# A change to a kernel

A Trainium2 kernel in raw Bass. Each change is traced through the code before it is run; then its result is given, and at the end why.

## The inputs

From the reference program:

~~~python
kernel_name = 'mk_decoder_postln_d1_seqx_r8_016e7c'
~~~

The reference program's inputs, by name, type and shape:

~~~text
x: float32 [16, 128, 256]
ctx_2048: float32 [16, 128, 256]
L0_attn_Wq: float32 [2048, 256]
L0_attn_Wk: float32 [2048, 256]
L0_attn_Wv: float32 [2048, 256]
L0_attn_Wa: float32 [2048, 256]
L0_attn_ba: float32 [2048]
L0_attn_Wb: float32 [16, 256]
L0_attn_bb: float32 [16]
L0_attn_Wg: float32 [2048, 256]
L0_attn_Wo: float32 [256, 2048]
L0_attn_qc_w: float32 [2048, 1, 4]
L0_attn_qc_b: float32 [2048]
L0_attn_kc_w: float32 [2048, 1, 4]
L0_attn_kc_b: float32 [2048]
L0_attn_vc_w: float32 [2048, 1, 4]
L0_attn_vc_b: float32 [2048]
L0_attn_ln_g: float32 [128]
L0_attn_ln_b: float32 [128]
L0_xattn_ssm_kernel: float32 [16, 256]
L0_xattn_D: float32 [16]
L0_ffn_gate_weight: float32 [64, 256]
L0_ffn_Wg: float32 [64, 176, 256]
L0_ffn_Wu: float32 [64, 176, 256]
L0_ffn_Wd: float32 [64, 256, 176]
L0_ffn_Sg: float32 [352, 256]
L0_ffn_Su: float32 [352, 256]
L0_ffn_Sd: float32 [256, 352]
~~~

## The kernel

This version passes the check below. Parts that the changes do not touch are left out, as marked.

~~~python
from contextlib import ExitStack
import concourse.bass as bass
import numpy as np
from concourse import mybir
FP32 = mybir.dt.float32
INT32 = mybir.dt.int32
UINT32 = mybir.dt.uint32
ALU = mybir.AluOpType
ACT = mybir.ActivationFunctionType
AXIS_X = mybir.AxisListType.X
P = 128
B, T, D = 16, 128, 256
H, DH = 16, 128
KT = D // P
TOK = B * T
TAPS = 4
EPS = 1e-5
DMA = 16
C = 16
NCHUNK = T // C
HK, HD2 = 16, 8
E, M, TOPK, GROUPS, TOPG, CAP = 64, 176, 6, 8, 3, 96
MS = 352
# ... lines 24 to 36 stand in the diff
    KINDS = 3
    UNITS = NQ * KINDS
    K_SCALE, Q_SCALE = 1.0 / DH, float(DH) ** -0.5
    with ExitStack() as ctx:
        m = Pool(nc, ctx)
        x_sb = m.sb("p1_x", [P, KT, TOK])
        head_sb = [m.sb(f"p1_w{i}", [P, KT * 4 * P + KINDS * (TAPS + 1)]) for i in range(2)]
# ... lines 44 to 50 left out
        ident = m.sb("p1_ident", [P, P])
# ... lines 52 to 58 left out
        bv = [m.sb(f"p1_bv{i}", [P, QB, P]) for i in range(2)]
        dec = [m.sb(f"p1_dec{i}", [P, QB, P]) for i in range(2)]
# ... lines 61 to 81 left out
        gram_out, bv_out, a_out = ([m.sem(f"p1_{n}_out{i}") for i in range(2)] for n in ("gram", "bv", "a"))
        block = ctx.enter_context(nc.Block())
        @block.sync
        def _(sp):
# ... lines 86 to 93 left out
            with sp.Fori(0, H // 2) as hp:
                for j in range(2):
                    h = hp * 2 + j
                    for n in range(NQ):
                        i = n % 2
                        at = hp * (2 * NQ) + j * NQ + n + 1
# ... lines 100 to 202 left out
        def _(act):
# ... lines 204 to 209 left out
            def first_tap(hp, j, u):
# ... lines 211 to 218 left out
                nc.scalar.activation(y[u % 4][:], ps_proj[u % 4][:], ACT.Identity,
                                     bias=par[j][:, kind, TAPS:TAPS + 1],
                                     scale=par[j][:, kind, TAPS - 1:TAPS]).then_inc(y_init, 1)
            def sigmoid(hp, j, u):
                at = hp * (2 * UNITS) + j * UNITS + u
# ... lines 224 to 226 left out
                else:
                    act.wait_ge(silu_done, hp * (2 * UNITS))
                nc.scalar.activation(sig[u % 2][:], y[u % 4][:], ACT.Sigmoid).then_inc(sig_done, 1)
            def copies(hp, j, n):
                at = hp * (2 * NQ) + j * NQ + n
                i = n % 2
                act.wait_ge(a_out[i], hp * (NQ * DMA) + (j * NQ + n) // 2 * DMA)
                act.wait_ge(a_done, at + 1)
                nc.scalar.activation(dec[i][:], ps_a[:], ACT.Sigmoid).then_inc(a_cp, 1)
                act.wait_ge(gram_out[i], hp * (NQ * DMA) + (j * NQ + n) // 2 * DMA)
                act.wait_ge(gram_done, at + 1)
                for half, scale, done in ((0, K_SCALE, gram_k_cp), (1, Q_SCALE, gram_q_cp)):
                    nc.scalar.activation(gram[i][:, :, :, half, :],
                                         ps_gram[:, :, half * T:(half + 1) * T].rearrange("p b (c s) -> p b c s", c=NCHUNK),
                                         ACT.Copy, scale=scale).then_inc(done, 1)
# ... lines 242 to 252 left out
        def _(dve):
            dve.wait_ge(beta_sig, 2)
            with dve.Fori(0, H // 2) as hp:
                for j in range(2):
                    h = hp * 2 + j
                    def conv(u):
                        kind = u % KINDS
                        at = hp * (2 * UNITS) + j * UNITS + u
                        dve.wait_ge(y_init, at + 1)
                        yv = y[u % 4][:].rearrange("p (b t) -> p b t", b=QB)
                        pv = ps_proj[u % 4][:].rearrange("p (b t) -> p b t", b=QB)
                        for s in range(1, TAPS):
                            if s > 1:
                                dve.wait_ge(tap, at * 2 + s - 1)
                            nc.vector.scalar_tensor_tensor(
                                out=yv[:, :, s:], in0=pv[:, :, 0:T - s],
                                scalar=par[j][:, kind, TAPS - 1 - s:TAPS - s],
                                in1=yv[:, :, s:], op0=ALU.mult, op1=ALU.add).then_inc(
# ... lines 271 to 273 left out
                    for n in range(NQ):
                        for kind in range(KINDS):
                            if n + 1 < NQ:
                                conv((n + 1) * KINDS + kind)
                        at = hp * (2 * NQ) + j * NQ + n
                        dve.wait_ge(gram_done, at + 1)
                        dve.wait_ge(bv_out[n % 2], hp * (NQ * DMA) + (j * NQ + n) // 2 * DMA)
                        for b in range(QB):
                            last = nc.vector.tensor_scalar(
# ... lines 283 to 337 stand in the diff
                    count[0] += 1
                    ins.then_inc(step_done, 1)
                    return count[0]
# ... lines 341 to 491 stand in the diff
    def done(self, ins):
        ins.then_inc(self.sem, 1)
        self.n += 1
        return self.n
    def after(self, n):
        self.eng.wait_ge(self.sem, self.base + n)
def moments(nc, st, stats, mean, var, tmp, width):
    me, ce, mo, co = (stats[:, :, i] for i in (1, 2, 4, 5))
    diff = st.done(nc.vector.tensor_tensor(out=tmp, in0=me, in1=mo, op=ALU.subtract))
    total = st.done(nc.vector.tensor_tensor(out=mean, in0=me, in1=mo, op=ALU.add))
    m2 = st.done(nc.vector.tensor_tensor(out=var, in0=ce, in1=co, op=ALU.add))
    st.after(diff)
    square = st.done(nc.vector.scalar_tensor_tensor(out=tmp, in0=tmp, scalar=0.25, in1=tmp, op0=ALU.mult, op1=ALU.mult))
    st.after(total)
    half = st.done(nc.vector.tensor_scalar(mean, mean, 0.5, None, ALU.mult))
    st.after(m2)
    scaled = st.done(nc.vector.tensor_scalar(var, var, 1.0 / width, EPS, ALU.mult, ALU.add))
    st.after(max(square, half, scaled))
    st.after(st.done(nc.vector.tensor_tensor(out=var, in0=var, in1=tmp, op=ALU.add)))
MOMENT_STEPS = 7
def attention_out(nc, x, xT, o_dram, wgT, woT, ln_g, ln_b, x1_dram, x1T_dram):
# ... lines 513 to 515 left out
    with ExitStack() as ctx:
# ... lines 517 to 521 left out
        ident = m.sb("p3_ident", [P, P])
# ... lines 523 to 525 left out
        on = [m.sb(f"p3_on{b}", [T, H, DH]) for b in range(PB)]
# ... lines 527 to 538 left out
        ps_t = [m.ps(f"p3_ps_t{i}", [DH, 4, T]) for i in range(2)]
        ps_o = [m.ps(f"p3_ps_o{b}", [T, 2 * D]) for b in range(PB)]
        ps_x = [m.ps(f"p3_ps_x{b}", [P, 4, T]) for b in range(PB)]
# ... lines 542 to 549 left out
        turned, affine = m.sem("p3_turned"), m.sem("p3_affine")
# ... lines 551 to 556 left out
        block = ctx.enter_context(nc.Block())
        STEPS = PB * (H + MOMENT_STEPS + H - 1) + PB * 2 + MOMENT_STEPS
# ... lines 559 to 700 left out
        ident = m.sb("p4_ident", [P, P])
# ... lines 702 to 723 left out
        block = ctx.enter_context(nc.Block())
# ... lines 725 to 845 left out
        def _(act):
            with act.Fori(0, B // 2) as p:
                row = act.snap(p * 2)
                for b in range(2):
                    act.wait_ge(x2_ready, p * 2 + b + 1)
                    act.dma_start(x2_dram[bass.ds(row + b, 1)].rearrange("a t n -> (a t) n"), x2[b][:]).then_inc(x2_out[b], DMA)
                for b in range(2):
                    act.wait_ge(x2t_out[b], p * DMA)
                    act.wait_ge(x2_turned, p * 2 + b + 1)
                    nc.scalar.copy(x2t[b][:].rearrange("p k t -> p (k t)"), ps_y[2 + b][:, 0, 0:D]).then_inc(x2t_cp, 1)
                    act.wait_ge(x2t_cp, p * 2 + b + 1)
                    act.dma_start(x2T_dram[:, bass.ds(row * T + b * T, T)].rearrange("(k q) t -> q k t", q=P),
                                  x2t[b][:]).then_inc(x2t_out[b], DMA)
def experts(nc, x2_dram, x2T_dram, gwT, sguT, sdT, wguT, wdT, buf_dram, eo_dram, out):
    NT = TOK // P
# ... lines 861 to 864 left out
    with ExitStack() as outer:
        m = Pool(nc, outer)
        acc = m.sb("p5_acc", [P, NT, D])
# ... lines 868 to 912 left out
            def _(sp):
                sp.dma_start(gw[:], gwT.rearrange("(k p) e -> p k e", p=P)).then_inc(r_in, DMA)
                sp.dma_start(xT[:], x2T_dram.rearrange("(k p) t -> p k t", p=P)).then_inc(r_in, DMA)
                sp.dma_start(sgu[:], sguT).then_inc(s_in, DMA)
                sp.dma_start(sd[:], sdT).then_inc(s_in, DMA)
                sp.dma_start(acc[:], x2_dram.rearrange("b t n -> t b n")).then_inc(x_in, DMA)
                sp.wait_ge(zero_made, 1)
                sp.dma_start(buf_dram.rearrange("(a p r) n -> p a (r n)", p=P, r=8),
                             zeros[:].unsqueeze(1).broadcast_to([P, SLOTS // (8 * P), 8 * D])).then_inc(zeroed, DMA)
                sp.wait_ge(zeroed, DMA)
# ... lines 923 to 1074 left out
        with ExitStack() as ctx:
            m = Pool(nc, ctx)
            NB = 4
# ... lines 1078 to 1096 left out
            def _(sp):
                with sp.Fori(0, E // NB) as q:
                    e0 = sp.snap(q * NB)
                    for i in range(NB):
                        sp.wait_ge(down_mm, q * NB)
                        sp.dma_start(wgu[i][:].rearrange("p k h m -> p (k h m)"), wguT[bass.ds(e0 + i, 1)]
                                     .rearrange("a p x -> (a p) x")).then_inc(w_in[i], DMA)
                        sp.dma_start(wd[i][:].rearrange("p h n -> p (h n)"), wdT[bass.ds(e0 + i, 1)]
                                     .rearrange("a p x -> (a p) x")).then_inc(w_in[i], DMA)
            @block.gpsimd
            def _(pool):
                nc.gpsimd.memset(ident[:], 0.0).then_inc(made, 1)
                pool.wait_ge(made, 1)
                nc.gpsimd.affine_select(out=ident[:], in_=ident[:], compare_op=ALU.not_equal, fill=1.0, base=0,
                                        pattern=[[-1, P]], channel_multiplier=1).then_inc(made, 1)
                with pool.Fori(0, E // NB) as q:
                    r0 = pool.snap(q * (NB * CAP))
                    for i in range(NB):
                        pool.wait_ge(x_turned, q * NB)
                        pool.dma_start(xe[i][:], buf_dram[bass.ds(r0 + i * CAP, CAP), :]).then_inc(x_in[i], DMA)
# ... lines 1117 to 1153 left out
            def _(act):
                with act.Fori(0, E // NB) as q:
                    r0 = act.snap(q * (NB * CAP))
                    def store(i):
                        act.wait_ge(y_out[i], q * DMA)
                        act.wait_ge(down_mm, q * NB + i + 1)
                        nc.scalar.copy(yo[i][:], ps_y[i % 2][0:CAP, 0, :]).then_inc(y_cp, 1)
                        act.wait_ge(y_cp, q * NB + i + 1)
                        act.dma_start(eo_dram[bass.ds(r0 + i * CAP, CAP), :], yo[i][:]).then_inc(y_out[i], DMA)
                    for i in range(NB):
                        act.wait_ge(up_mm, q * NB + i + 1)
                        nc.scalar.activation(sg[i][:].rearrange("p h c -> p (h c)"), ps_e[i][:, 0, 0:2 * CAP],
                                             ACT.Sigmoid).then_inc(sig_done, 1)
                        if i >= 1:
                            store(i - 1)
                    store(NB - 1)
                for i in range(NB):
                    act.wait_ge(y_out[i], DMA * E // NB)
# ... lines 1172 to 1186 left out
        with ExitStack() as ctx:
# ... lines 1188 to 1202 left out
            def _(pool):
# ... lines 1204 to 1208 left out
                for i in range(NT):
                    if i >= NG:
                        pool.wait_ge(summed, i - NG + 1)
                    for k in range(TOPK):
                        nc.gpsimd.indirect_dma_start(
                            out=got[i % NG][:, k, :], out_offset=None, in_=eo_dram,
                            in_offset=bass.IndirectOffsetOnAxis(ap=slot_i[:, k, i:i + 1], axis=0)).then_inc(fetched[i % NG], DMA)
# ... lines 1216 to 1219 left out
            def _(dve):
                n_row = 2 * (1 + TOPK) + MOMENT_STEPS
                with dve.Fori(0, NT // NG) as q:
                    st = Steps(dve, steps, q * (2 * n_row))
                    for p in range(NG // 2):
# ... lines 1225 to 1232 left out
                        for k in range(TOPK):
                            for b, (y, sh, g) in enumerate(pair):
                                if k:
                                    st.after(last[b])
                                ins = nc.vector.scalar_tensor_tensor(
# ... lines 1238 to 1240 left out
                        for b, (y, sh, g) in enumerate(pair):
                            st.after(last[b])
                            dve.wait_ge(y_ready, q * NG + 2 * p)
                            nc.vector.tensor_tensor(out=ysum[b][:], in0=y, in1=sh, op=ALU.add).then_inc(summed, 1)
                        for b, (y, sh, g) in enumerate(pair):
                            dve.wait_ge(summed, q * NG + g + 1)
                            done = st.done(nc.vector.bn_stats(out=rstats[:, b, :], in_=ysum[b][:]))
                        st.after(done)
                        moments(nc, st, rstats[:], rm[:], rr[:], rt[:], D)
                        dve.sem_inc(row_var, 1)
                        dve.wait_ge(row_rstd, q * (NG // 2) + p + 1)
                        for b, (y, sh, g) in enumerate(pair):
                            dve.wait_ge(y_out[b], q * (NG // 2 * DMA) + p * DMA)
                            nc.vector.tensor_scalar(yf[b][:], ysum[b][:], rm[:, b:b + 1], rr[:, b:b + 1], ALU.subtract,
                                                    ALU.mult).then_inc(y_ready, 1)
                    assert st.n == 2 * n_row, (st.n, n_row)
            @block.sync
            def _(sp):
                with sp.Fori(0, NT // 2) as p:
                    row = sp.snap(p * 2)
                    for b in range(2):
                        sp.wait_ge(y_ready, p * 2 + b + 1)
                        sp.dma_start(out[bass.ds(row + b, 1)].rearrange("a t n -> (a t) n"), yf[b][:]).then_inc(y_out[b], DMA)
                for b in range(2):
                    sp.wait_ge(y_out[b], DMA * NT // 2)
INPUTS = ("x", "xT", "w_heads", "ba", "wbT", "bb_col", "bb_row", "wgT", "woT", "ln_g", "ln_b", "ctxR", "kpad", "dcol",
          "gwT", "sguT", "sdT", "wguT", "wdT")
def decoder_layer(nc, i, out):
    def scratch(name, *shape):
# ... lines 1270 to 1276 stand in the diff
    projections(nc, i["xT"], i["w_heads"], i["ba"], i["wbT"], i["bb_col"], i["bb_row"], a, bv, gram, beta)
    recurrence(nc, a, bv, gram, beta, hist, o)
    attention_out(nc, i["x"], i["xT"], o, i["wgT"], i["woT"], i["ln_g"], i["ln_b"], x1, x1T)
    long_conv(nc, i["ctxR"], i["kpad"], i["dcol"], x1, x1T, scratch("filters", HK, 3 * P), x2, x2T)
    experts(nc, x2, x2T, i["gwT"], i["sguT"], i["sdT"], i["wguT"], i["wdT"],
            scratch("expert_in", SLOTS, D), scratch("expert_out", SLOTS, D), out)
def host_layout(i):
# ... lines 1284 to 1290 left out
    ctx = np.asarray(i["ctx_2048"]).reshape(B, P, KT, P)[:, :, :, ::-1].transpose(3, 2, 0, 1)
# ... lines 1292 to 1316 left out
~~~

## The check

Each version is built for the chip and then run in the instruction-level simulator with its race detector on. The run must end, and the outputs must be finite and agree with the reference within bounds. A version can fail by a data race, a semaphore race, a deadlock, NaN or inf, wrong values, a read of memory that it has not written, or a refusal by the build. The simulator fills memory that was never written with NaN and refuses most reads of bytes that still belong to an earlier tile.

## Change 1, to the kernel above

~~~diff
--- before.py
+++ after.py
@@ -24,13 +24,21 @@
 SLOTS = E * CAP
 class Pool:
     def __init__(self, nc, ctx):
-        self.nc, self.ctx = nc, ctx
+        self.nc, self.ctx, self.sems = nc, ctx, []
     def sb(self, name, shape, dt=FP32):
         return self.ctx.enter_context(self.nc.sbuf_tensor(name, shape, dt))
     def ps(self, name, shape):
         return self.ctx.enter_context(self.nc.psum_tensor(name, shape, FP32))
     def sem(self, name):
-        return self.ctx.enter_context(self.nc.semaphore(name))
+        self.sems.append(self.ctx.enter_context(self.nc.semaphore(name)))
+        return self.sems[-1]
+def clear(nc, sems):
+    numbers = sorted(s.num for s in sems)
+    assert numbers == list(range(numbers[0], numbers[-1] + 1))
+    with nc.Block() as block:
+        @block.sync
+        def _(sp):
+            sp.sem_clear(range(numbers[0], numbers[-1] + 1))
 def projections(nc, xT, w_heads, ba, wbT, bb_col, bb_row, a_dram, bv_dram, gram_dram, beta_dram):
     QB = 4
     NQ = B // QB
@@ -283,55 +291,108 @@
                                 bv[n % 2][:, b, :], ps_v[:, b, :],
                                 beta_t[:, n * QB + b, bass.ds(h, 1)], None, ALU.mult)
                         last.then_inc(bv_cp, 1)
+        used = m.sems
+    clear(nc, used)
 def recurrence(nc, a_dram, bv_dram, gram_dram, beta_dram, hist_dram, o_dram):
     GR = 2
     BG = B // GR
-    HU = H // 2
-    UNITS = BG * 2
+    HU = H // 4
+    UB = H // HU
+    UNITS = BG * UB
+    NTURN = 8
+    HALF = C // 2
     OLD = T - 2 * C
-    SPANS = ((0, 2, C), (2, 4, 3 * C), (4, NCHUNK - 1, OLD))
+    ROUNDS = NCHUNK - 1
+    DROWS = 2 * C
+    PIECE = 2 * C
+    LEAVES = GR * NCHUNK
+    ORDER = ((0, 3, 12, 10, 3), (3, ROUNDS, 14, 8, 4))
     with ExitStack() as ctx:
         m = Pool(nc, ctx)
         hist = [m.sb(f"p2_hist{g}", [P, OLD, DH]) for g in range(GR)]
         zo = [m.sb(f"p2_zo{g}", [P, 2, C, DH]) for g in range(GR)]
-        dec = [m.sb(f"p2_dec{g}", [P, C, DH]) for g in range(GR)]
-        bv = [m.sb(f"p2_bv{g}", [P, C, DH]) for g in range(GR)]
+        dec = [m.sb(f"p2_dec{half}", [P, HALF, DH]) for half in range(2)]
         gd = [m.sb(f"p2_gd{g}", [P, C, 2 * C]) for g in range(GR)]
         beta = [m.sb(f"p2_beta{g}", [P, C]) for g in range(GR)]
         w = [m.sb(f"p2_w{g}", [P, C + 1, DH]) for g in range(GR)]
-        turned = [m.sb(f"p2_turned{i}", [C + OLD, HU, DH]) for i in range(2)]
-        gcol = [m.sb(f"p2_gcol{i}", [C + OLD, HU, 2 * C]) for i in range(2)]
+        pp = m.sb("p2_pp", [P, HALF, DH])
+        turned = [m.sb(f"p2_turned{i}", [C + OLD, HU, DH]) for i in range(NTURN)]
+        gcol = [m.sb(f"p2_gcol{i}", [C + OLD, HU, 2 * C]) for i in range(NTURN)]
         z_turn = m.sb("p2_z_turn", [DH, P, 2 * C])
+        x_o = m.sb("p2_x_o", [P, 4, DH])
         ident = m.sb("p2_ident", [P, P])
+        NDZ, NDO, DU = 2, 2, 4
+        diag_z = [m.sb(f"p2_diag_z{i}", [P, DU, P]) for i in range(NDZ)]
+        diag_o = [m.sb(f"p2_diag_o{i}", [P, DU, P]) for i in range(NDO)]
         ps_z = [m.ps(f"p2_ps_z{i}", [DH, H, 2 * C]) for i in range(2)]
-        ps_t = [m.ps(f"p2_ps_t{i}", [P, 4, DH]) for i in range(4)]
+        ps_t = [m.ps(f"p2_ps_t{i}", [P, 4, DH]) for i in range(2)]
+        ps_x = [m.ps(f"p2_ps_x{i}", [P, 4, DH]) for i in range(4)]
+        Z_FILLS = ((0, 1), (1, 2), (2, 4), (4, 6), (6, 8))
+        O_FILLS = ((0, 4), (4, 8))
+        FILLS = len(Z_FILLS) + len(O_FILLS)
+        O_BANK = 1
+        DUNITS = HALF * HALF // DU
         zo_zero = m.sem("p2_zo_zero")
         cleared = m.sem("p2_cleared")
-        leaf_in = [m.sem(f"p2_leaf_in{g}") for g in range(GR)]
+        lo_in = m.sem("p2_lo_in")
+        hi_in = m.sem("p2_hi_in")
+        bv_in = [m.sem(f"p2_bv_in{g}") for g in range(GR)]
+        gd_in = [m.sem(f"p2_gd_in{g}") for g in range(GR)]
         step_done = m.sem("p2_step_done")
-        leaf_done = [m.sem(f"p2_leaf_done{g}") for g in range(GR)]
+        half_done = m.sem("p2_half_done")
+        leaf_done = m.sem("p2_leaf_done")
+        diag_z_made = m.sem("p2_diag_z_made")
+        diag_o_made = m.sem("p2_diag_o_made")
+        diag_z_used = m.sem("p2_diag_z_used")
+        diag_o_used = m.sem("p2_diag_o_used")
+        x_done = m.sem("p2_x_done")
+        x_z_read = m.sem("p2_x_z_read")
+        o_copied = m.sem("p2_o_copied")
+        o_scaled = m.sem("p2_o_scaled")
+        o_final = m.sem("p2_o_final")
         o_out = [m.sem(f"p2_o_out{g}") for g in range(GR)]
         hist_done = [m.sem(f"p2_hist_done{g}") for g in range(GR)]
+        first_rows = [m.sem(f"p2_first_rows{g}") for g in range(GR)]
         kept = [m.sem(f"p2_kept{g}") for g in range(GR)]
-        turned_in = [m.sem(f"p2_turned_in{i}") for i in range(2)]
+        turned_in = [m.sem(f"p2_turned_in{i}") for i in range(NTURN)]
         mm_done = m.sem("p2_mm_done")
+        u_saved = [m.sem(f"p2_u_saved{g}") for g in range(GR)]
         hist_saved = [m.sem(f"p2_hist_saved{g}") for g in range(GR)]
         z_cp = m.sem("p2_z_cp")
         t_done = m.sem("p2_t_done")
         t_cp = m.sem("p2_t_cp")
         zo_ready = [m.sem(f"p2_zo_ready{g}") for g in range(GR)]
+        TD = 2
+        TB = 2 * C // 4
+        FREE = 1
+        with nc.Block() as start:
+            @start.sync
+            def _(sp):
+                for sem in (*zo_ready, o_final, mm_done, z_cp, t_done, t_cp):
+                    sp.sem_inc(sem, FREE)
+                sp.sem_inc(diag_o_used, NDO)
         block = ctx.enter_context(nc.Block())
-        NLOAD = 4
-        TD = 3
-        TB = 2 * C // 4
-        STEPS = sum(1 + s for s in range(1, C)) + sum(2 + s for s in range(C)) + 2 * C
-        def seq_rows(dram, g, c):
-            return dram[g * BG:(g + 1) * BG, :, bass.ds(c * C, C), :].rearrange("b h t i -> (b h) t i")
+        TRI = HALF * (HALF + 1) // 2
+        STEPS = ((HALF - 1) + (TRI - HALF) + HALF + TRI + 2 * HALF
+                 + 2 + len(Z_FILLS)
+                 + (HALF - 1) + (TRI - HALF) + HALF + TRI + 3 * HALF - 1 + 1)
+        def pieces(c):
+            return [(r, min(PIECE, c * C - r)) for r in range(DROWS, c * C, PIECE)]
+        def carried(c):
+            return sum(len(pieces(before)) for before in range(c))
+        def seq_rows(dram, g, t0, n):
+            return dram[g * BG:(g + 1) * BG, :, bass.ds(t0, n), :].rearrange("b h t i -> (b h) t i")
+        def o_share(g):
+            return zo[g][:, 0, 1 + HALF:5 + HALF, :], x_o[:]
+        def following(c, g):
+            return (c, g + 1) if g + 1 < GR else (c + 1, 0)
         @block.vector
         def _(dve):
             for g in range(GR):
                 nc.vector.memset(zo[g][:], 0.0).then_inc(zo_zero, 1)
-            def chunk(c, g):
+                nc.vector.memset(hist[g][:, 0:DROWS], 0.0).then_inc(zo_zero, 1)
+            def leaf(c, g):
+                at = c * GR + g
                 base = c * (GR * STEPS) + g * STEPS
                 count = [0]
                 def done(ins):
@@ -341,151 +402,334 @@
                 def after(n):
                     if n:
                         dve.wait_ge(step_done, base + n)
-                dve.wait_ge(leaf_in[g], c * (NLOAD * DMA) + NLOAD * DMA)
-                dve.wait_ge(zo_ready[g], c)
-                dve.wait_ge(kept[g], c)
-                dve.wait_ge(zo_zero, GR)
+                def mul(out, in0, in1):
+                    return done(nc.vector.tensor_tensor(out=out, in0=in0, in1=in1, op=ALU.mult))
+                def add_scaled(acc, row, scalar):
+                    return done(nc.vector.scalar_tensor_tensor(out=acc, in0=row, scalar=scalar, in1=acc,
+                                                               op0=ALU.mult, op1=ALU.add))
+                def take_u(s):
+                    return done(nc.vector.scalar_tensor_tensor(
+                        out=w[g][:, 1 + s, :], in0=zo[g][:, 0, s, :], scalar=beta[g][:, s:s + 1],
+                        in1=w[g][:, 1 + s, :], op0=ALU.mult, op1=ALU.subtract, reverse1=True))
+                dve.wait_ge(lo_in, c * (GR * DMA) + (g + 1) * DMA)
+                dve.wait_ge(bv_in[g], c * DMA + DMA)
+                dve.wait_ge(gd_in[g], c * (2 * DMA) + 2 * DMA)
+                dve.wait_ge(zo_ready[g], c + FREE)
+                dve.wait_ge(zo_zero, 2 * GR)
                 w_at = z_at = o_at = u_at = 0
-                for s in range(C + 1):
+                for s in range(HALF + 1):
+                    if s == HALF:
+                        after(w_at)
+                        dve.sem_inc(half_done, 1)
                     for r in range(-1, s):
-                        if 0 < s < C:
+                        if 0 < s < HALF:
                             after(max(z_at, w_at))
                             if r < 0:
-                                z_at = done(nc.vector.tensor_tensor(out=zo[g][:, 0, s, :], in0=zo[g][:, 0, s, :],
-                                                                    in1=w[g][:, 0, :], op=ALU.mult))
+                                z_at = mul(zo[g][:, 0, s, :], zo[g][:, 0, s, :], w[g][:, 0, :])
                             else:
-                                z_at = done(nc.vector.scalar_tensor_tensor(
-                                    out=zo[g][:, 0, s, :], in0=w[g][:, 1 + r, :], scalar=gd[g][:, r, s:s + 1],
-                                    in1=zo[g][:, 0, s, :], op0=ALU.mult, op1=ALU.add))
+                                z_at = add_scaled(zo[g][:, 0, s, :], w[g][:, 1 + r, :], gd[g][:, r, s:s + 1])
                         if s > 0:
                             after(max(o_at, w_at, u_at))
                             if r < 0:
-                                o_at = done(nc.vector.tensor_tensor(out=zo[g][:, 1, s - 1, :], in0=zo[g][:, 1, s - 1, :],
-                                                                    in1=w[g][:, 0, :], op=ALU.mult))
+                                o_at = mul(zo[g][:, 1, s - 1, :], zo[g][:, 1, s - 1, :], w[g][:, 0, :])
                             else:
-                                o_at = done(nc.vector.scalar_tensor_tensor(
-                                    out=zo[g][:, 1, s - 1, :], in0=w[g][:, 1 + r, :],
-                                    scalar=gd[g][:, r, C + s - 1:C + s], in1=zo[g][:, 1, s - 1, :],
-                                    op0=ALU.mult, op1=ALU.add))
-                    if s < C:
+                                o_at = add_scaled(zo[g][:, 1, s - 1, :], w[g][:, 1 + r, :], gd[g][:, r, C + s - 1:C + s])
+                    if s < HALF:
                         after(z_at)
-                        u_at = done(nc.vector.scalar_tensor_tensor(
-                            out=w[g][:, 1 + s, :], in0=zo[g][:, 0, s, :], scalar=beta[g][:, s:s + 1],
-                            in1=bv[g][:, s, :], op0=ALU.mult, op1=ALU.subtract, reverse1=True))
-                        after(max(z_at, o_at))
+                        u_at = take_u(s)
+                        after(max(z_at, o_at, u_at if s == HALF - 1 else 0))
                         if s == 0:
-                            w_at = done(nc.vector.tensor_copy(w[g][:, 0, :], dec[g][:, 0, :]))
+                            w_at = done(nc.vector.tensor_copy(w[g][:, 0, :], dec[0][:, 0, :]))
                         else:
-                            w_at = done(nc.vector.tensor_tensor(
-                                out=w[g][:, 0:1 + s, :], in0=w[g][:, 0:1 + s, :],
-                                in1=dec[g][:, s:s + 1, :].broadcast_to([P, 1 + s, DH]), op=ALU.mult))
-                assert count[0] == STEPS
+                            w_at = mul(w[g][:, 0:1 + s, :], w[g][:, 0:1 + s, :],
+                                       dec[0][:, s:s + 1, :].broadcast_to([P, 1 + s, DH]))
+                for f in range(2):
+                    h_at = mul(zo[g][:, f, HALF:, :], zo[g][:, f, HALF:, :], w[g][:, 0:1, :].broadcast_to([P, HALF, DH]))
+                dve.wait_ge(hi_in, c * (GR * DMA) + (g + 1) * DMA)
+                dve.wait_ge(o_final, c * (GR * len(O_FILLS)) + g * len(O_FILLS) + FREE)
+                z_at = o_at = h_at
+                w_at = u_at = p_at = 0
+                fill = 0
+                for k in range(HALF + 1):
+                    s = HALF + k
+                    if fill < len(Z_FILLS) and Z_FILLS[fill][0] == k:
+                        k0, k1 = Z_FILLS[fill]
+                        fill += 1
+                        dve.wait_ge(x_done, c * (GR * FILLS) + g * FILLS + fill)
+                        after(h_at)
+                        z_at = count[0] + 1
+                        count[0] += 1
+                        nc.vector.tensor_tensor(out=zo[g][:, 0, HALF + k0:HALF + k1, :],
+                                                in0=zo[g][:, 0, HALF + k0:HALF + k1, :],
+                                                in1=ps_x[(fill - 1) % 4][:, 0:k1 - k0, :], op=ALU.add).then_inc(step_done, 1)
+                        after(z_at)
+                        dve.sem_inc(x_z_read, 1)
+                    for r in range(-1, k):
+                        if 0 < k < HALF:
+                            after(max(z_at, w_at, p_at))
+                            if r < 0:
+                                z_at = mul(zo[g][:, 0, s, :], zo[g][:, 0, s, :], pp[:, k - 1, :])
+                            else:
+                                z_at = add_scaled(zo[g][:, 0, s, :], w[g][:, 1 + HALF + r, :], gd[g][:, HALF + r, s:s + 1])
+                        if k > 0:
+                            after(max(o_at, w_at, u_at, p_at))
+                            if r < 0:
+                                o_at = mul(zo[g][:, 1, s - 1, :], zo[g][:, 1, s - 1, :], pp[:, k - 1, :])
+                            else:
+                                o_at = add_scaled(zo[g][:, 1, s - 1, :], w[g][:, 1 + HALF + r, :],
+                                                  gd[g][:, HALF + r, C + s - 1:C + s])
+                    if k < HALF:
+                        after(z_at)
+                        u_at = take_u(s)
+                        if k == 0:
+                            p_at = done(nc.vector.tensor_copy(pp[:, 0, :], dec[1][:, 0, :]))
+                        else:
+                            p_at = mul(pp[:, k, :], pp[:, k - 1, :], dec[1][:, k, :])
+                            after(max(z_at, o_at))
+                            w_at = mul(w[g][:, 1 + HALF:1 + s, :], w[g][:, 1 + HALF:1 + s, :],
+                                       dec[1][:, k:k + 1, :].broadcast_to([P, k, DH]))
+                mul(zo[g][:, 0, 0:1 + HALF, :], w[g][:, 0:1 + HALF, :], pp[:, HALF - 1:HALF, :].broadcast_to([P, 1 + HALF, DH]))
+                assert count[0] == STEPS, (count[0], STEPS)
                 after(count[0])
-                dve.sem_inc(leaf_done[g], 1)
+                dve.sem_inc(leaf_done, 1)
+                nc.vector.tensor_tensor(out=hist[g][:, 0:DROWS], in0=hist[g][:, 0:DROWS],
+                                        in1=zo[g][:, 0, 0:1, :].broadcast_to([P, DROWS, DH]),
+                                        op=ALU.mult).then_inc(first_rows[g], 1)
             with dve.Fori(0, NCHUNK) as c:
                 for g in range(GR):
-                    chunk(c, g)
+                    leaf(c, g)
         @block.gpsimd
         def _(pool):
-            for g in range(GR):
-                nc.gpsimd.memset(hist[g][:], 0.0).then_inc(cleared, 1)
+            for i in range(NTURN):
+                nc.gpsimd.memset(turned[i][:], 0.0).then_inc(cleared, 1)
+                nc.gpsimd.memset(gcol[i][:], 0.0).then_inc(cleared, 1)
             nc.gpsimd.memset(ident[:], 0.0).then_inc(cleared, 1)
-            pool.wait_ge(cleared, GR + 1)
+            pool.wait_ge(cleared, 2 * NTURN + 1)
             nc.gpsimd.affine_select(out=ident[:], in_=ident[:], compare_op=ALU.not_equal, fill=1.0, base=0,
                                     pattern=[[-1, P]], channel_multiplier=1).then_inc(cleared, 1)
-            def load(c, g):
-                for dst, dram in ((dec[g], a_dram), (bv[g], bv_dram)):
-                    pool.dma_start(dst[:], seq_rows(dram, g, c)).then_inc(leaf_in[g], DMA)
+            def load_half(c, g, half):
+                pool.dma_start(dec[half][:], seq_rows(a_dram, g, c * C + half * HALF, HALF)).then_inc((lo_in, hi_in)[half], DMA)
+            def load_gram(c, g):
+                pool.dma_start(w[g][:, 1:, :], seq_rows(bv_dram, g, c * C, C)).then_inc(bv_in[g], DMA)
                 pool.dma_start(gd[g][:], gram_dram[g * BG:(g + 1) * BG, :, bass.ds(c * C, C), bass.ds(c * (2 * C), 2 * C)]
-                               .rearrange("b h t e -> (b h) t e")).then_inc(leaf_in[g], DMA)
+                               .rearrange("b h t e -> (b h) t e")).then_inc(gd_in[g], DMA)
                 pool.dma_start(beta[g][:], beta_dram[g * BG:(g + 1) * BG, :, bass.ds(c * C, C)]
-                               .rearrange("b h t -> (b h) t")).then_inc(leaf_in[g], DMA)
-            def store(c, g):
-                pool.dma_start(seq_rows(o_dram, g, c)[:, :, 0:DH], zo[g][:, 1]).then_inc(o_out[g], DMA)
-            for g in range(GR):
-                load(0, g)
-            pool.wait_ge(cleared, GR + 2)
-            for c0, c1, old in SPANS:
-                with pool.Fori(c0, c1) as c:
-                    for g in range(GR):
-                        pool.wait_ge(leaf_done[g], c + 1)
-                        store(c, g)
-                        load(c + 1, g)
-                        pool.wait_ge(kept[g], c)
-                        nc.gpsimd.tensor_tensor(out=hist[g][:, 0:old], in0=hist[g][:, 0:old],
-                                                in1=w[g][:, 0:1, :].broadcast_to([P, old, DH]),
+                               .rearrange("b h t -> (b h) t")).then_inc(gd_in[g], DMA)
+            def diagonals(c, g, load_next=True):
+                at = c * (GR * DUNITS) + g * DUNITS
+                pool.wait_ge(gd_in[g], c * (2 * DMA) + 2 * DMA)
+                for u in range(DUNITS):
+                    if u == NDZ and load_next:
+                        pool.wait_ge(half_done, c * GR + g + 1)
+                        load_half(*following(c, g), 0)
+                    k, r0 = divmod(u * DU, HALF)
+                    if not (u < NDZ and isinstance(c, int) and c == 0 and g == 0):
+                        pool.wait_ge(diag_z_used, at + u + 1 - NDZ)
+                    nc.gpsimd.tensor_tensor(out=diag_z[u % NDZ][:], in0=ident[:].unsqueeze(1).broadcast_to([P, DU, P]),
+                                            in1=gd[g][:, r0:r0 + DU, HALF + k:HALF + k + 1].broadcast_to([P, DU, P]),
+                                            op=ALU.mult).then_inc(diag_z_made, 1)
+            def outputs(c, g):
+                n = len(O_FILLS)
+                for j, (k0, k1) in enumerate(O_FILLS):
+                    pool.wait_ge(o_copied, c * (GR * n) + g * n + j + 1)
+                    nc.gpsimd.tensor_tensor(out=pp[:, k0:k1, :], in0=o_share(g)[j], in1=pp[:, k0:k1, :],
+                                            op=ALU.mult).then_inc(o_scaled, 1)
+                    pool.wait_ge(o_scaled, c * (GR * n) + g * n + j + 1)
+                    nc.gpsimd.tensor_tensor(out=zo[g][:, 1, HALF + k0:HALF + k1, :], in0=zo[g][:, 1, HALF + k0:HALF + k1, :],
+                                            in1=pp[:, k0:k1, :], op=ALU.add).then_inc(o_final, 1)
+                pool.wait_ge(o_final, c * (GR * n) + (g + 1) * n + FREE)
+                pool.dma_start(seq_rows(o_dram, g, c * C, C)[:, :, 0:DH], zo[g][:, 1]).then_inc(o_out[g], DMA)
+            load_half(0, 0, 0)
+            load_gram(0, 0)
+            load_half(0, 0, 1)
+            load_gram(0, 1)
+            pool.wait_ge(cleared, 2 * NTURN + 2)
+            diagonals(0, 0)
+            for c in range(ROUNDS):
+                for g in range(GR):
+                    pool.wait_ge(leaf_done, c * GR + g + 1)
+                    if c:
+                        pool.wait_ge(kept[g], c * 2)
+                    for j, (r0, rows) in enumerate(pieces(c)):
+                        if j == 1:
+                            load_half(*following(c, g), 1)
+                        nc.gpsimd.tensor_tensor(out=hist[g][:, r0:r0 + rows], in0=hist[g][:, r0:r0 + rows],
+                                                in1=zo[g][:, 0, 0:1, :].broadcast_to([P, rows, DH]),
                                                 op=ALU.mult).then_inc(hist_done[g], 1)
-            for g in range(GR):
-                pool.wait_ge(leaf_done[g], NCHUNK)
-                store(NCHUNK - 1, g)
+                    if len(pieces(c)) < 2:
+                        load_half(*following(c, g), 1)
+                    pool.wait_ge(first_rows[g], c + 1)
+                    if c + 1 < ROUNDS:
+                        nc.gpsimd.tensor_copy(hist[g][:, c * C:c * C + HALF, :], zo[g][:, 0, 1:1 + HALF, :]).then_inc(kept[g], 1)
+                        nc.gpsimd.tensor_copy(hist[g][:, c * C + HALF:(c + 1) * C, :], w[g][:, 1 + HALF:, :]).then_inc(kept[g], 1)
+                        pool.wait_ge(kept[g], (c + 1) * 2)
+                    outputs(c, g)
+                    pool.wait_ge(u_saved[g], (c + 1) * 2 * DMA)
+                    load_gram(c + 1, g)
+                    diagonals(*following(c, g))
+            last = NCHUNK - 1
+            pool.wait_ge(leaf_done, last * GR + 1)
+            load_half(last, 1, 1)
+            outputs(last, 0)
+            diagonals(last, 1, load_next=False)
+            pool.wait_ge(leaf_done, LEAVES)
+            outputs(last, 1)
             for g in range(GR):
                 pool.wait_ge(o_out[g], DMA * NCHUNK)
         @block.sync
         def _(sp):
-            for c0, c1, old in SPANS:
-                with sp.Fori(c0, c1) as c:
-                    row0, col0 = sp.snap(c * C), sp.snap((c + 1) * (2 * C))
-                    for g in range(GR):
-                        sp.wait_ge(leaf_done[g], c + 1)
-                        sp.dma_start(hist_dram[g, :, 0:C, :], w[g][:, 1:, :]).then_inc(hist_saved[g], DMA)
-                        sp.wait_ge(hist_done[g], c + 1)
-                        sp.dma_start(hist_dram[g, :, C:C + old, :], hist[g][:, 0:old]).then_inc(hist_saved[g], DMA)
-                        for u in range(UNITS):
-                            n = g * UNITS + u
-                            i = n % 2
-                            b, h0 = u // 2, u % 2 * HU
-                            sp.wait_ge(mm_done, c * (GR * UNITS) + max(n - 1, 0))
-                            sp.dma_start(gcol[i][0:C], gram_dram[g * BG + b, h0:h0 + HU, bass.ds(row0, C), bass.ds(col0, 2 * C)]
-                                         .rearrange("h r e -> r h e")).then_inc(turned_in[i], DMA)
-                            sp.dma_start(gcol[i][C:C + old], gram_dram[g * BG + b, h0:h0 + HU, 0:old, bass.ds(col0, 2 * C)]
-                                         .rearrange("h r e -> r h e")).then_inc(turned_in[i], DMA)
-                            if u == 0:
-                                sp.wait_ge(hist_saved[g], c * (2 * DMA) + 2 * DMA)
-                            sp.dma_start(turned[i][0:C + old], hist_dram[g, u * HU:(u + 1) * HU, 0:C + old].rearrange("h r i -> r h i")).then_inc(turned_in[i], DMA)
+            def by_seq(g, r0, n):
+                return hist_dram[g, r0:r0 + n].rearrange("r p i -> p r i")
+            for c in range(ROUNDS):
+                rows, t1 = (c + 1) * C, (c + 1) * 2 * C
+                for g in range(GR):
+                    sp.wait_ge(leaf_done, c * GR + g + 1)
+                    sp.dma_start(by_seq(g, c * C, HALF), zo[g][:, 0, 1:1 + HALF, :]).then_inc(u_saved[g], DMA)
+                    sp.dma_start(by_seq(g, c * C + HALF, HALF), w[g][:, 1 + HALF:, :]).then_inc(u_saved[g], DMA)
+                    if c:
+                        sp.wait_ge(first_rows[g], c + 1)
+                        n = min(DROWS, c * C)
+                        sp.dma_start(by_seq(g, 0, n), hist[g][:, 0:n]).then_inc(hist_saved[g], DMA)
+                    for j, (r0, n) in enumerate(pieces(c)):
+                        sp.wait_ge(hist_done[g], carried(c) + j + 1)
+                        sp.dma_start(by_seq(g, r0, n), hist[g][:, r0:r0 + n]).then_inc(hist_saved[g], DMA)
+                    for u in range(UNITS):
+                        n = g * UNITS + u
+                        i = n % NTURN
+                        b, h0 = u // UB, u % UB * HU
+                        if c or n >= NTURN:
+                            sp.wait_ge(mm_done, c * (GR * UNITS) + n - NTURN + 1 + FREE)
+                        sp.dma_start(gcol[i][0:rows], gram_dram[g * BG + b, h0:h0 + HU, 0:rows, t1:t1 + 2 * C]
+                                     .rearrange("h r e -> r h e")).then_inc(turned_in[i], DMA)
+                        if u == 0:
+                            sp.wait_ge(u_saved[g], (c + 1) * 2 * DMA)
+                            if c:
+                                sp.wait_ge(hist_saved[g], (carried(c + 1) + c) * DMA)
+                        sp.dma_start(turned[i][0:rows], hist_dram[g, 0:rows, u * HU:(u + 1) * HU]).then_inc(turned_in[i], DMA)
         @block.tensor
         def _(pe):
-            pe.wait_ge(cleared, GR + 2)
-            for c0, c1, old in SPANS:
+            pe.wait_ge(cleared, 2 * NTURN + 2)
+            def cross_z(c, g, between=lambda u: None):
+                at = c * (GR * DUNITS) + g * DUNITS
+                pe.wait_ge(half_done, c * GR + g + 1)
+                if not (isinstance(c, int) and c == 0 and g == 0):
+                    pe.wait_ge(o_copied, c * (GR * len(O_FILLS)) + g * len(O_FILLS))
+                u = 0
+                for j, (k0, k1) in enumerate(Z_FILLS):
+                    if j == 4:
+                        pe.wait_ge(x_z_read, c * (GR * len(Z_FILLS)) + g * len(Z_FILLS) + 1)
+                    for k in range(k0, k1):
+                        for q in range(HALF // DU):
+                            pe.wait_ge(diag_z_made, at + u + 1)
+                            for e in range(DU):
+                                r = q * DU + e
+                                last = nc.tensor.matmul(ps_x[j % 4][:, k - k0, :], diag_z[u % NDZ][:, e, :], w[g][:, 1 + r, :],
+                                                        start=(r == 0), stop=(r == HALF - 1))
+                            last.then_inc(diag_z_used, 1)
+                            u += 1
+                            if not (k == k1 - 1 and q == HALF // DU - 1):
+                                between(u)
+                    pe.wait_ge(diag_z_used, at + u)
+                    pe.sem_inc(x_done, 1)
+                    between(u)
+            def cross_o(c, g, between=lambda u: None):
+                at = c * (GR * DUNITS) + g * DUNITS
+                pe.wait_ge(x_z_read, c * (GR * len(Z_FILLS)) + g * len(Z_FILLS) + 3)
+                u = 0
+                for j, (k0, k1) in enumerate(O_FILLS):
+                    for k in range(k0, k1):
+                        for q in range(HALF // DU):
+                            pe.wait_ge(diag_o_made, at + u + 1)
+                            for e in range(DU):
+                                r = q * DU + e
+                                last = nc.tensor.matmul(ps_x[O_BANK + j][:, k - k0, :], diag_o[u % NDO][:, e, :],
+                                                        w[g][:, 1 + r, :], start=(r == 0), stop=(r == HALF - 1))
+                            last.then_inc(diag_o_used, 1)
+                            u += 1
+                            between(u)
+                    pe.wait_ge(diag_o_used, at + u + NDO)
+                    pe.sem_inc(x_done, 1)
+            cross_z(0, 0)
+            for c0, c1, o_units, first, z_units in ORDER:
                 with pe.Fori(c0, c1) as c:
                     for g in range(GR):
-                        for u in range(UNITS):
+                        def history(u):
                             n = g * UNITS + u
-                            i = n % 2
-                            k = g * BG + u // 2
-                            pe.wait_ge(turned_in[i], c * (GR * UNITS // 2 * TD * DMA) + (n // 2 + 1) * TD * DMA)
-                            pe.wait_ge(z_cp, c * (GR * BG) + k - 1 if k >= 2 else c * (GR * BG))
+                            i = n % NTURN
+                            k = g * BG + u // UB
+                            pe.wait_ge(turned_in[i], c * (GR * UNITS // NTURN * TD * DMA) + (n // NTURN + 1) * TD * DMA)
+                            pe.wait_ge(z_cp, (c * (GR * BG) + k - 1 if k >= 2 else c * (GR * BG)) + FREE)
                             for h in range(HU):
-                                last = nc.tensor.matmul(ps_z[k % 2][:, u % 2 * HU + h, :], turned[i][0:C + old, h, :],
-                                                        gcol[i][0:C + old, h, :],
-                                                        start=True, stop=True)
+                                last = nc.tensor.matmul(ps_z[k % 2][:, u % UB * HU + h, :], turned[i][:, h, :],
+                                                        gcol[i][:, h, :], start=True, stop=True)
                             last.then_inc(mm_done, 1)
-                        pe.wait_ge(z_cp, c * (GR * BG) + (g + 1) * BG)
+                        todo = list(range(UNITS))
+                        def history_past(units):
+                            def between(u):
+                                if todo and u > units:
+                                    history(todo.pop(0))
+                            return between
+                        cross_o(c, g, history_past(o_units))
+                        for _ in range(min(first, len(todo))):
+                            history(todo.pop(0))
+                        cross_z(*following(c, g), history_past(z_units))
+                        for u in todo:
+                            history(u)
+                        pe.wait_ge(z_cp, c * (GR * BG) + (g + 1) * BG + FREE)
                         for t in range(TB):
                             k = g * TB + t
-                            pe.wait_ge(t_cp, c * (GR * TB) + k - 3 if k >= 4 else c * (GR * TB))
+                            pe.wait_ge(t_cp, (c * (GR * TB) + k - 1 if k >= 2 else c * (GR * TB)) + FREE)
                             for e in range(4):
-                                last = nc.tensor.transpose(ps_t[t % 4][:, e, :], z_turn[:, :, t * 4 + e], ident[:])
+                                last = nc.tensor.transpose(ps_t[t % 2][:, e, :], z_turn[:, :, t * 4 + e], ident[:])
                             last.then_inc(t_done, 1)
+            cross_o(NCHUNK - 1, 0)
+            cross_z(NCHUNK - 1, 1)
+            cross_o(NCHUNK - 1, 1)
         @block.scalar
         def _(act):
-            for c0, c1, old in SPANS:
+            act.wait_ge(cleared, 2 * NTURN + 2)
+            def diagonals(c, g, between=lambda u: None):
+                at = c * (GR * DUNITS) + g * DUNITS
+                act.wait_ge(half_done, c * GR + g + 1)
+                for u in range(DUNITS):
+                    k, r0 = divmod(u * DU, HALF)
+                    act.wait_ge(diag_o_used, at + u + 1)
+                    for e in range(DU):
+                        last = nc.scalar.activation(diag_o[u % NDO][:, e, :], ident[:], ACT.Copy,
+                                                    scale=gd[g][:, r0 + e, C + HALF + k:C + HALF + k + 1])
+                    last.then_inc(diag_o_made, 1)
+                    between(u + 1)
+                act.wait_ge(leaf_done, c * GR + g + 1)
+                for j, dst in enumerate(o_share(g)):
+                    act.wait_ge(x_done, c * (GR * FILLS) + g * FILLS + len(Z_FILLS) + j + 1)
+                    nc.scalar.copy(dst, ps_x[O_BANK + j][:]).then_inc(o_copied, 1)
+            for c0, c1, o_units, _, _ in ORDER:
                 with act.Fori(c0, c1) as c:
                     for g in range(GR):
-                        for b in range(BG):
+                        todo = list(range(BG))
+                        def batch_row(b):
                             k = g * BG + b
-                            act.wait_ge(mm_done, c * (GR * UNITS) + 2 * k + 2)
+                            act.wait_ge(mm_done, c * (GR * UNITS) + (k + 1) * UB + FREE)
                             if b == 0:
-                                act.wait_ge(t_done, c * (GR * TB) + g * TB)
+                                act.wait_ge(t_done, c * (GR * TB) + g * TB + FREE)
                             nc.scalar.copy(z_turn[:, b * H:(b + 1) * H, :], ps_z[k % 2][:]).then_inc(z_cp, 1)
-                        act.wait_ge(hist_saved[g], c * (2 * DMA) + 2 * DMA)
-                        nc.scalar.copy(hist[g][:, bass.ds((c * C) % OLD, C), :], w[g][:, 1:, :]).then_inc(kept[g], 1)
+                        def between(u):
+                            if todo and u > o_units + (todo[0] + 1) * UB:
+                                batch_row(todo.pop(0))
+                        diagonals(c, g, between)
+                        for b in todo:
+                            batch_row(b)
                         act.wait_ge(o_out[g], c * DMA + DMA)
+                        act.wait_ge(u_saved[g], c * (2 * DMA) + 2 * DMA)
                         for t in range(TB):
-                            act.wait_ge(t_done, c * (GR * TB) + g * TB + t + 1)
-                            last = nc.scalar.copy(zo[g][:].rearrange("p f s i -> p (f s) i")[:, 4 * t:4 * t + 4, :],
-                                                  ps_t[t % 4][:]).then_inc(t_cp, 1)
-                        act.wait_ge(t_cp, c * (GR * TB) + (g + 1) * TB)
+                            act.wait_ge(t_done, c * (GR * TB) + g * TB + t + 1 + FREE)
+                            nc.scalar.copy(zo[g][:].rearrange("p f s i -> p (f s) i")[:, 4 * t:4 * t + 4, :],
+                                           ps_t[t % 2][:]).then_inc(t_cp, 1)
+                        act.wait_ge(t_cp, c * (GR * TB) + (g + 1) * TB + FREE)
                         act.sem_inc(zo_ready[g], 1)
+            for g in range(GR):
+                diagonals(NCHUNK - 1, g)
+                act.wait_ge(o_scaled, LEAVES * len(O_FILLS) - (GR - 1 - g) * len(O_FILLS))
 class Steps:
     def __init__(self, eng, sem, base):
         self.eng, self.sem, self.base, self.n = eng, sem, base, 0
@@ -1270,7 +1514,7 @@
         return nc.dram_tensor(name, list(shape), FP32).ap()
     a, bv = scratch("decays", B, H, T, DH), scratch("beta_v", B, H, T, DH)
     gram, beta = scratch("gram", B, H, T, 2 * T), scratch("beta", B, H, T)
-    hist = scratch("history", 2, P, T - C, DH)
+    hist = scratch("history", 2, T - C, P, DH)
     o = scratch("heads_out", B, H, T, DH + 32)
     x1, x1T = scratch("x1", B, T, D), scratch("x1T", D, TOK)
     x2, x2T = scratch("x2", B, T, D), scratch("x2T", D, TOK)
~~~

### Trace

1. The diff in order.
 - `Pool.sem` records semaphores; the new `clear` clears a number range; `projections` calls it last.
 - `recurrence` splits each chunk into halves of 8. `dec` is shared by both groups; `bv` lands in `w`. New buffers: `pp`, `x_o`, `diag_z`, `diag_o`. `turned`/`gcol` go from 2 to 8, `ps_t` from 4 to 2, and `ps_x` has 4.
 - A `start` block pre-increments semaphores.
 - `leaf` replaces `chunk`; the Pool, sync, PE and ACT streams are rewritten.
 - `history` becomes `(2, T - C, P, DH)`.

2. Does it fit? Bytes per partition: hist 98304, zo 32768, dec 8192, gd 4096, beta 128, w 17408, pp 4096, turned 16384, gcol 4096, z_turn 16384, x_o 2048, ident 512, diagonals 8192. The sum is 212608. The old list: 98304+32768+16384+16384+4096+128+17408+8192+2048+16384+512 = 212608, the same total. PSUM: 2+2+4 tiles of 2048 B make exactly 8 banks.

3. Does the clear race? `clear` stands after the `with` of `projections`, in its own Block, so that phase's Block has closed. The closing lines of some streams and the allocator are not printed; no printed line shows an increment pending. It stays a residual risk.

4. Does `assert count[0] == STEPS` hold? First half: z 7+28, o 8+36, u and w 16, total 95. Then 2 muls and 5 fills. Second half: z 35, o 44, u+p+w 8+8+7=23, final mul 1. The total is 205, and the formula gives 35+44+16+2+5+35+44+23+1 = 205.

5. Are DVE's own hazards waited? At k=1 the z step waits `max(z_at, w_at, p_at)`; `p_at` follows `u_at` of k=0, so `w[:, 9]` is ready. The o step waits `u_at` and `h_at`. `pp[:, k - 1]` is covered by `p_at`. The final mul follows `after(...)` on w and p at k=8. `zo[:, 0, 8]`, which it overwrites, was last read by `take_u(8)`. The hist mul follows `after(count[0])`.

6. Is the split arithmetic right? `half_done` leaves `w[1..8]` decayed to the end of the half. Cross z adds sum of `gd[r, 8+k]*w[1+r]` before the `pp[k-1]` multiply; fills come at k=0,1,2,4,6, before their rows are used. Cross o is multiplied by `pp[k]` in `outputs`, matching row 8+k. The final mul puts the whole decay in `zo[0,0]` and scaled early rows in `zo[0,1:9]`.

7. Shared `dec`: `load_half(next, 0)` waits `half_done`, after `after(w_at)`. `load_half(next, 1)` waits `leaf_done`. For (7,1), the low half comes from `diagonals(7,0)` and the high half from the explicit call. Only one DMA at a time is in flight on `lo_in` or `hi_in`. `pp` and `x_o`: the next leaf waits `o_final` at c*4+2g+1, which covers all earlier outputs.

8. `w` and `gd` reload: `load_gram(c+1, g)` follows `outputs` and `u_saved >= (c+1)*32`. `outputs` waited `o_copied`, behind ACT, `x_done` and cross_o, so PE's reads of `w` and ACT's reads of `gd` are finished.

9. Diagonal slots: for `diag_z`, leaf (0,1), u=0 waits `at+u-1` = 15, unit 14, the last user of slot 0. For `diag_o` the start block adds 2, so u=0 passes at 1 and 2 and u=2 waits 3, unit 0 used. PE's `diag_o_used >= at + u + NDO` agrees.

10. Do `ps_x` banks collide? Z fills use 0,1,2,3,0; fill 4 waits one `x_z_read`. Cross o takes banks 1 and 2 after three reads. The next cross_z waits every earlier `o_copied` and the next `half_done`, which in DVE order follows the reads of banks 3 and 0. The Trainium skill says a collision is per bank and quadrant, so ACT on bank 1 while PE writes bank 2 is clear. `start=True` clears bits of the whole bank, not data, and groups in one bank run one after another; interleaved `history` writes `ps_z`.

11. History counts: 64 units per round. Slot reuse at c=0, n=8 waits `mm_done` 1+FREE; at c=1, n=0 waits 64-7+1=58, prior unit 56 done. `turned_in` grows 8*2*16=256 per round and slot. `z_cp` at k=2 waits copy 0; `t_cp` at k=2 likewise. All 112 rows are read; rows above `rows` are zero from Pool memsets. Does sync's DMA outrun them? Its `leaf_done` needs `x_done`, and PE waited `cleared >= 18`. Closed.

12. Hist rows: c=3 handles (32,16), c=6 handles (32,32),(64,32). Rows 0:32 are DVE's, zeroed first, and Pool's copy waits `first_rows`. Does DVE's next multiply meet that copy? Pool waits `kept`, then stores o; ACT waits `o_out` before `zo_ready`. `hist_saved` at c=6: `carried(7)` = 1+1+2+2 = 6, plus 6, so 12 DMAs; sync issued one first-row DMA in rounds 1..6 and 6 pieces. The DRAM shape `[2,112,128,128]` matches `by_seq`. Overwriting it needs the next `leaf_done`, behind the transposes.

13. Deadlock? PE at (c,0): cross_o with four units, ten more units, then cross_z(c,1). Unit 8 needs ACT's first `batch_row`, after ACT's o copies, which need only finished cross_o and `leaf_done`. History needs sync and `hist_done`, ahead of `outputs`. cross_z(c,1) needs `half_done` with `zo_ready[1]` from the previous round; diagonals come after `outputs(c,0)`. For g=1, cross_z(c+1,0) needs `zo_ready[0]`, raised earlier in the ACT round; its high half loads at `leaf_done(c,1)`. The transposes follow. The tail (7,0), (7,1) matches on all engines.

14. Operands: no Pool instruction touches PSUM; `o_share` is SBUF. ACT copies PSUM to SBUF. The ACT per-partition scale is a `[P,1]` pointer, a form the Trainium skill describes for ScalarE.

15. Weighing: no fault followed to a failure. The riskiest new access is the bv load into `w[g][:, 1:, :]`, closed by `outputs` and `pool.wait_ge(u_saved[g], (c + 1) * 2 * DMA)`. The semaphore clear is the remaining doubt. The forecast is a pass.

Verdict before the run: it passes the check (chance of passing: 80 in 100).

### Result

The version passed the check.

## Why change 1 passed

A near version was refused by the build:

~~~text
ValueError: I-3449 (InstTensorTensor): ins[0], tensor 'p2_ps_x1', is in PSUM, which the Pool engine (nc.gpsimd) cannot read or write, and the compiler refuses it. Issue this instruction on nc.vector or nc.scalar, or give it a tensor in SBUF
  line 1504, in decoder_layer: recurrence(nc, a, bv, gram, beta, hist, o)
  line 486, in recurrence: @block.gpsimd
  line 552, in _: outputs(c, g)
  line 521, in outputs: nc.gpsimd.tensor_tensor(out=pp[:, k0:k1, :], in0=ps_x[O_BANK + j][:], in1=pp[:, k0:k1, :],
~~~

From that version to this one (the hunks that bear on the fault; 8 others are left out):

~~~diff
--- before.py
+++ after.py
@@ -310,4 +320,5 @@
         gcol = [m.sb(f"p2_gcol{i}", [C + OLD, HU, 2 * C]) for i in range(NTURN)]
         z_turn = m.sb("p2_z_turn", [DH, P, 2 * C])
+        x_o = m.sb("p2_x_o", [P, 4, DH])
         ident = m.sb("p2_ident", [P, P])
         NDZ, NDO, DU = 2, 2, 4
@@ -337,4 +348,5 @@
         x_done = m.sem("p2_x_done")
         x_z_read = m.sem("p2_x_z_read")
+        o_copied = m.sem("p2_o_copied")
         o_scaled = m.sem("p2_o_scaled")
         o_final = m.sem("p2_o_final")
@@ -370,4 +383,6 @@
         def seq_rows(dram, g, t0, n):
             return dram[g * BG:(g + 1) * BG, :, bass.ds(t0, n), :].rearrange("b h t i -> (b h) t i")
+        def o_share(g):
+            return zo[g][:, 0, 1 + HALF:5 + HALF, :], x_o[:]
         def following(c, g):
             return (c, g + 1) if g + 1 < GR else (c + 1, 0)
@@ -515,9 +530,8 @@
                                             op=ALU.mult).then_inc(diag_z_made, 1)
             def outputs(c, g):
-                at = c * (GR * FILLS) + g * FILLS + len(Z_FILLS)
                 n = len(O_FILLS)
                 for j, (k0, k1) in enumerate(O_FILLS):
-                    pool.wait_ge(x_done, at + j + 1)
-                    nc.gpsimd.tensor_tensor(out=pp[:, k0:k1, :], in0=ps_x[O_BANK + j][:], in1=pp[:, k0:k1, :],
+                    pool.wait_ge(o_copied, c * (GR * n) + g * n + j + 1)
+                    nc.gpsimd.tensor_tensor(out=pp[:, k0:k1, :], in0=o_share(g)[j], in1=pp[:, k0:k1, :],
                                             op=ALU.mult).then_inc(o_scaled, 1)
                     pool.wait_ge(o_scaled, c * (GR * n) + g * n + j + 1)
@@ -600,5 +614,5 @@
                 pe.wait_ge(half_done, c * GR + g + 1)
                 if not (isinstance(c, int) and c == 0 and g == 0):
-                    pe.wait_ge(o_scaled, c * (GR * len(O_FILLS)) + g * len(O_FILLS))
+                    pe.wait_ge(o_copied, c * (GR * len(O_FILLS)) + g * len(O_FILLS))
                 u = 0
                 for j, (k0, k1) in enumerate(Z_FILLS):
@@ -687,4 +700,8 @@
                     last.then_inc(diag_o_made, 1)
                     between(u + 1)
+                act.wait_ge(leaf_done, c * GR + g + 1)
+                for j, dst in enumerate(o_share(g)):
+                    act.wait_ge(x_done, c * (GR * FILLS) + g * FILLS + len(Z_FILLS) + j + 1)
+                    nc.scalar.copy(dst, ps_x[O_BANK + j][:]).then_inc(o_copied, 1)
             for c0, c1, o_units, _, _ in ORDER:
                 with act.Fori(c0, c1) as c:
~~~

The easiest place to break was the output half-share: PE leaves it in `ps_x`, and Pool finishes the row. The rule comes from the message and the Trainium skill's PSUM page: Pool cannot read or write PSUM. The near version issued `nc.gpsimd.tensor_tensor` with `in0=ps_x[O_BANK + j][:]` and was refused at build with "is in PSUM, which the Pool engine (nc.gpsimd) cannot read or write", naming `p2_ps_x1`, bank `O_BANK` with j=0.

Here ACT evacuates first: `nc.scalar.copy(dst, ps_x[O_BANK + j][:]).then_inc(o_copied, 1)`. Pool takes `in0=o_share(g)[j]`, which is `zo[g][:, 0, 1 + HALF:5 + HALF, :]` or `x_o`, both in SBUF, after `pool.wait_ge(o_copied, ...)`.

The detour holds in order. ACT waits `leaf_done` before overwriting those `zo` rows, whose values `take_u` has consumed by then. `x_o` is reused only after a later `leaf_done`, and that leaf waited `o_final`. `cross_z` waits `o_copied` before writing banks 1 and 2 again. The refusal shows only the operand rule; no version with these waits missing is shown.

On a chip. No chip run of this version is shown, and a pass in the simulator leaves that open.

The trace in hindsight. The forecast was right. Step 14 decides the near version's point: "no Pool instruction touches PSUM; `o_share` is SBUF". Steps 7 and 10 close the order of `x_o` and of banks 1 and 2. Recounted: 212608 bytes, 205 steps, 18 for `cleared`, waits 2 and 58 on `mm_done`, 12 history DMAs; all agree. Step 13's unit counts hold for rounds 0 to 2 only: in rounds 3 to 6 `ORDER` gives `cross_o` two units and eight more before `cross_z`; unit 8 is still among them, so the argument stands. Step 9's "u=0 passes at 1 and 2" should read that u=0 waits 1 and u=1 waits 2. 

Step 3 rested on left-out lines, the ends of the `projections` streams; the pass settles for the checker that the numbers are contiguous and the clear is ordered. Step 15 names the `bv` load as riskiest; the near version failed instead at the operand that step 14 covers.

To carry over. When work on a matmul result moves to Pool, check each operand's memory: PSUM must first be copied to SBUF by ScalarE or VectorE. Then check that the staging rows are dead before the copy and that the bank's next writer waits for it.
